# A change to a kernel

A Trainium2 kernel in raw Bass. Each change is traced through the code before it is run; then its result is given, and at the end why.

## The inputs

From the reference program:

~~~python
kernel_name = 'mk_adaln_d2_jaxref_r8_6cb7f1'
~~~

The reference program's inputs, by name, type and shape:

~~~text
L0_attn_x: float32 [8, 1024, 128]
L0_attn_time_decay: float32 [128]
L0_attn_time_first: float32 [128]
L0_attn_time_mix_k: float32 [128]
L0_attn_time_mix_v: float32 [128]
L0_attn_time_mix_r: float32 [128]
L0_attn_Wk: float32 [128, 128]
L0_attn_Wv: float32 [128, 128]
L0_attn_Wr: float32 [128, 128]
L0_attn_Wo: float32 [128, 128]
L0_ffn_centroids: float32 [8, 128]
L0_ffn_w1: float32 [8, 128, 512]
L0_ffn_b1: float32 [8, 512]
L0_ffn_w2: float32 [8, 512, 128]
L0_ffn_b2: float32 [8, 128]
L0_ffn_gamma: float32 [8, 128]
L0_ffn_beta: float32 [8, 128]
L0_c: float32 [8, 128]
L0_wmod: float32 [128, 768]
L1_attn_Wq: float32 [3, 128, 128]
L1_attn_bq: float32 [3, 128]
L1_attn_Wk: float32 [3, 128, 128]
L1_attn_bk: float32 [3, 128]
L1_attn_Wv: float32 [3, 128, 128]
L1_attn_bv: float32 [3, 128]
L1_attn_Wo: float32 [3, 128, 128]
L1_attn_bo: float32 [3, 128]
L1_attn_omega: float32 [3, 8, 4]
L1_attn_ln1_g: float32 [3, 128]
L1_attn_ln1_b: float32 [3, 128]
L1_attn_ln2_g: float32 [3, 128]
L1_attn_ln2_b: float32 [3, 128]
L1_attn_W1: float32 [3, 128, 512]
L1_attn_bf1: float32 [3, 512]
L1_attn_W2: float32 [3, 512, 128]
L1_attn_bf2: float32 [3, 128]
L1_ffn_tile_sigs: float32 [8, 32]
L1_ffn_W: float32 [8, 128, 128]
L1_ffn_b: float32 [8, 128]
L1_c: float32 [8, 128]
L1_wmod: float32 [128, 768]
~~~

## The kernel

This version passes the check below. Parts that the changes do not touch are left out, as marked.

~~~python
from contextlib import ExitStack
import numpy as np
import concourse.bass as bass
from concourse import mybir
F32 = mybir.dt.float32
BF16 = mybir.dt.bfloat16
I32 = mybir.dt.int32
U32 = mybir.dt.uint32
ALU = mybir.AluOpType
ACT = mybir.ActivationFunctionType
AX = mybir.AxisListType.X
P = 128
# ... lines 13 to 94 left out
    def begin(self, step, before=0):
# ... lines 96 to 357 left out
        bank = lambda s, i: k.ps[4 * s + i]
# ... lines 359 to 636 left out
                nc.tensor.matmul(bank(1, R)[:, 0:CPB * PT], cst(k, "before"), picked, start=True, stop=True)
# ... lines 638 to 683 left out
        past, before = (t[:, 0:TABLE * E].rearrange("p (t e) -> p t e", e=E) for t in (past_all, y_all))
# ... lines 685 to 701 left out
        bank = lambda s, i: k.ps[4 * s + i]
# ... lines 703 to 963 left out
                    nc.tensor.matmul(bank(0, N)[:, 0:CPB * E], cst(k, "before"), flat, start=True, stop=True)
# ... lines 965 to 1025 left out
def attention(nc, k, ins, out):
    with ExitStack() as ctx:
# ... lines 1028 to 1095 left out
        bank = lambda s, i: k.psum[:, (4 * s + i) * G:(4 * s + i + 1) * G]
# ... lines 1097 to 1136 left out
        with nc.Block() as block:
# ... lines 1138 to 1582 left out
            def _(pe):
# ... lines 1584 to 1586 left out
                def transposed_input(a):
                    if a.n > 1:
                        pe.wait_ge(hT_taken, a.n - 1)
                    for c in range(GC):
                        pe.wait_ge(*a.input[c])
                        last = nc.tensor.transpose(bank(a.s, 0)[:, c * P:(c + 1) * P], xn[a.t][:, c, :], ident)
                    last.then_inc(xT_ready, 1)
                def values(a):
                    pe.wait_ge(xT_taken, a.n * 2 + XT_PLACED)
                    if a.n > 2:
                        pe.wait_ge(second_added, a.n - 2)
                    mm(bank(a.s, 1), k.wv[:, a.l, :], xT[:], start=True, stop=True).then_inc(kqv_ready, 1)
                def keys(a):
                    mm(bank(a.s, 0), k.w4[:, WK, a.l, :], xT[:], start=True, stop=True).then_inc(kqv_ready, 1)
# ... lines 1601 to 1604 left out
                def values_turned(a):
                    pe.wait_ge(kqv_taken, a.n * 5 + VALUES_IN)
                    for c in range(GC):
                        last = nc.tensor.transpose(bank(a.s, 1)[:, c * P:(c + 1) * P], vT[:, c * P:(c + 1) * P], ident)
                    last.then_inc(vtok_ready, 1)
# ... lines 1610 to 1637 left out
                def scores(p, i, part):
                    if i == 0 and part == 0:
                        pe.wait_ge(sum_taken, p.n + 1)
                        pe.wait_ge(values_placed, p.n * 3 + MASKED)
                        pe.wait_ge(feat_taken, p.n * 4 + KEYS_MASKED)
                    for j in range(4 * part, 4 * part + 4):
                        g = 8 * i + j
                        for h in two:
                            for e in two:
                                last = mm(pair(p.s, 1 - i)[half_of(e), h * G + j * P // 2:h * G + (j + 1) * P // 2],
                                          kb[p.s][half_of(h), g, 2 * e:2 * e + 2, :].rearrange("p b i -> p (b i)"),
                                          qa[p.s][half_of(h), g, 2 * h:2 * h + 2, :].rearrange("p a i -> p (a i)"), start=True, stop=True)
                    if part:
                        last.then_inc(score_ready, 1)
                def carried(p, i):
                    if i == 0:
                        pe.wait_ge(state_ready, p.n + 1)
                        if p.n > 1:
                            pe.wait_ge(hid_taken, (p.n - 1) * FT)
                    else:
                        pe.wait_ge(carried_first, p.n + 1)
                    for j in range(GC):
                        for c in (i, 3 - i):
                            g = 4 * c + j
                            for h in two:
                                last = mm(bank(1 - p.s, 2 + c // 2)[half_of((h + c) % 2), g % 8 * GW:(g % 8 + 1) * GW],
                                          qa[p.s][half_of(h), g, 2 * h:2 * h + 2, :].rearrange("p a i -> p (a i)"),
                                          state[p.s][half_of(h), :, g], start=(i == 0 and j == 0), stop=False, skip_group_check=True)
                    if i == 0:
                        last.then_inc(carried_first, 1)
                def weighed(p, i, part):
                    if part == 0:
                        pe.wait_ge(weight_ready, p.n * 2 + i + 1)
                        pe.wait_ge(values_placed, p.n * 3 + BY_BLOCK)
                    for j in range(4 * part, 4 * part + 4):
                        g = 8 * i + j
                        for a in range(HQ):
                            last = mm(bank(1 - p.s, 2 + i)[quad((a + 2 * part) % 4), j * GW:(j + 1) * GW], weights[p.s][:, i, a // 2, j, a % 2, :],
                                      vb[p.s][:, g, a, :, :].rearrange("p b e -> p (b e)"), start=False, stop=True, skip_group_check=True)
                    if part:
                        last.then_inc(out_ready, 1)
                def output_weights(p, i):
                    if p.n == 0 and i == 0:
                        pe.wait_ge(turned_loaded, 32)
                    pe.wait_ge(att_ready, p.n * 2 + i + 1)
                    for c in (2 * i, 2 * i + 1):
                        last = mm(bank(p.s, 1)[:, c * D:(c + 1) * D], attT[:, c * P:(c + 1) * P], (wo_turned if c % 2 else k.w4[:, WO])[:, p.l, :], start=True, stop=True)
                    if i:
                        last.then_inc(wo_ready, 1)
                def middle_turned(p):
                    pe.wait_ge(hn_ready, p.n + 1)
                    for c in range(GC):
                        last = nc.tensor.transpose(bank(p.s, 0)[:, c * P:(c + 1) * P], hn[p.s][:, c, :], ident)
                    last.then_inc(hT_ready, 1)
                def feed_forward_in(f, t):
                    if t == 0:
                        pe.wait_ge(hT_taken, f.n + 1)
                    if t > 1:
                        pe.wait_ge(hid_taken, f.n * FT + t - 1)
                    mm(bank(f.w, 2 + t % 2), k.w1[:, f.l, t * P:(t + 1) * P], hT[:], start=True, stop=True).then_inc(hid_ready, 1)
                def feed_forward_out(f, t):
                    if t == 0:
                        pe.wait_ge(first_added, min(f.n + 2, JOBS))
                    pe.wait_ge(hid_taken, f.n * FT + t + 1)
                    for c in range(GC):
                        last = mm(bank(f.w, 1)[:, c * D:(c + 1) * D], hidden[f.w][:, t, c * P:(c + 1) * P], k.w2[:, f.l, t, :],
                                  start=(t == 0 and c == 0), stop=(t == FT - 1), skip_group_check=True)
                    if t == FT - 1:
                        last.then_inc(ff_ready, 1)
                def tile_turned(i):
                    n, u = unit(i)
                    part = PARTS[u]
                    pe.wait_ge(t_xn_ready, i + 1)
                    if i > 1:
                        pe.wait_ge(t_hT_ready, i - 1)
                    for j, r in enumerate(range(part.start, part.stop)):
                        last = nc.tensor.transpose(t_bank(i)[:, j * P:(j + 1) * P], rows[n][:, r, :], ident)
                    last.then_inc(t_xT_ready, 1)
                def tile_products(i):
                    n, u = unit(i)
                    part = PARTS[u]
                    if i > 1:
                        pe.wait_ge(y_biased, i - 1)
                    pe.wait_ge(weights_ready, 1 if u == 0 else 2)
                    pe.wait_ge(t_hT_ready, i + 1)
                    for j, r in enumerate(range(part.start, part.stop)):
                        for q in range(P // TB):
                            last = mm(y_bank(i)[q * TB:(q + 1) * TB, j * D:(j + 1) * D], t_hT[i % 4][:, j * P + q * TB:j * P + (q + 1) * TB],
                                      t_weights[:, r * (P // TB) + q, :], start=True, stop=True)
                    last.then_inc(y_ready, 1)
                def tiles():
                    for i in range(NB * UNITS):
                        tile_products(i)
# ... lines 1731 to 1765 stand in the diff
                    if a:
                        features(a, p)
                    if p:
                        output_weights(p, 0)
                        output_weights(p, 1)
                    if f:
                        feed_forward_in(f, 3)
                    if a:
                        keys_turned(a)
                    if f:
                        feed_forward_out(f, 0)
                        feed_forward_out(f, 1)
                    if a:
                        sums(a, 0)
                        sums(a, 1)
                        sums(a, 2)
                    if f:
                        feed_forward_out(f, 2)
                    if a:
                        sums(a, 3)
                    if p:
                        middle_turned(p)
                    if f:
                        feed_forward_out(f, 3)
                    if f and not a and not p:
                        tile_turned(0)
                        tile_turned(1)
                for i in SLOTS:
                    slot(job(i), job(i - 1), job(i - 2))
                tiles()
VEC_STEPS = HALVES * 2 * L * (6 + 1 + 1)
POOL_STEPS = HALVES * 2 * (L * (1 + 1) + 2)
def build(nc, ins, out, parts=("mixer", "experts", "attention")):
    with ExitStack() as ctx:
        k = Kept()
        ctx.enter_context(nc.allow_non_contiguous_dma(reason="small parameters that are loaded one channel to a partition"))
        m = k.m = Mem(nc, ctx)
        k.psum = ctx.enter_context(nc.psum_tensor("psum", [P, 8 * G], F32))
        k.ps = [k.psum[:, i * G:(i + 1) * G] for i in range(8)]
        k.stored = m.sem("stored")
        k.const = m.sb("const", [P, NCONST])
        k.zero = m.sb("zero", [P, 1])
        k.x = m.sb("x", [P, NCHUNK, D])
        k.mod = m.sb("mod", [P, 2, 6, NB])
        k.ca1, k.sa1, k.ga1, k.gb1 = (m.sb(f"{r}1_rows", [P, NB, D]) for r in ("ca", "sa", "ga", "gb"))
        k.w4 = m.sb("attn_w", [P, 3, L, D])
        k.wv = m.sb("attn_wv", [P, L, D])
        k.bias_v = m.sb("attn_bias_v", [P, L])
        k.w1 = m.sb("attn_w1", [P, L, FF])
        k.w2 = m.sb("attn_w2", [P, L, FT, D])
        k.bf1 = m.sb("attn_bf1", [P, L, FT])
        k.cols = m.sb("attn_cols", [P, 6, L])
        k.rows = m.sb("attn_rows", [P, 6, L, D])
        k.omega = m.sb("omega", [P, L, P])
        k.tilesT = m.sb("tilesT", [P, PT, D])
        k.tile_pos = m.sb("tile_pos", [P, CPB], U32)
        k.block_tile, k.block_at = m.sb("block_tile", [P, TBLOCKS]), m.sb("block_at", [P, TBLOCKS], I32)
        k.mod_rows = nc.dram_tensor("mod_rows", [2 * 6 * NB, D], F32).ap()
        k.tile_rows = [nc.dram_tensor(f"tile_rows{b}", [TROWS * P, D], F32).ap() for b in range(NB)]
        k.rows_by_queue = [m.sem(f"rows_by_queue{q}") for q in range(TQ)]
        k.rows_by_pool = [m.sem(f"rows_by_pool{q}") for q in range(TQ)]
        with ExitStack() as first:
            m0 = Mem(nc, first)
            k.gb0 = m0.sb("gb0_rows", [P, NB, D])
            k.ew1 = m0.sb("expert_w1", [P, E, FF])
            k.ew2 = m0.sb("expert_w2", [P, E, FT, D])
            k.eb1 = m0.sb("expert_b1", [P, E * FT])
            k.eb2 = m0.sb("expert_b2", [P, E, D])
            k.egamma, k.ebeta, k.centroids = (m0.sb(r, [P, E]) for r in ("expert_gamma", "expert_beta", "centroids"))
            with ExitStack() as mixing:
                m1 = Mem(nc, mixing)
                k.ga0 = m1.sb("ga0_rows", [P, NB, D])
                k.mixed = m1.sb("mixed", [P, 2, 3, D])
                k.woT = m1.sb("woT", [P, D])
                k.choice = m1.sb("choice", [P, CPB, PT])
                k.wv_heads = m1.sb("attn_wv_heads", [P, L, D])
                k.omega_rep = m1.sb("omega_rep", [P, L, M // 2])
                k.w, k.uw, k.nuw, k.first = (m1.sb(r, [P, 1]) for r in ("w", "uw", "nuw", "first"))
                setup(nc, k, ins)
                if "mixer" in parts:
# ... lines 1846 to 1869 left out
~~~

## The check

Each version is built for the chip and then run in the instruction-level simulator with its race detector on. The run must end, and the outputs must be finite and agree with the reference within bounds. A version can fail by a data race, a semaphore race, a deadlock, NaN or inf, wrong values, a read of memory that it has not written, or a refusal by the build. The simulator fills memory that was never written with NaN and refuses most reads of bytes that still belong to an earlier tile.

## Change 1, to the kernel above

~~~diff
--- before.py
+++ after.py
@@ -1731,35 +1731,26 @@
                         if i + 2 < NB * UNITS:
                             tile_turned(i + 2)
                 def slot(a, p, f):
-                    if p:
-                        scores(p, 0, 0)
                     if a:
                         transposed_input(a)
-                    if p:
-                        scores(p, 0, 1)
-                        scores(p, 1, 0)
-                    if a:
                         values(a)
-                    if p:
-                        scores(p, 1, 1)
-                    if a:
                         keys(a)
-                    if p:
-                        carried(p, 0)
-                        weighed(p, 0, 0)
-                    if a:
                         values_turned(a)
-                    if p:
-                        carried(p, 1)
                     if f:
                         feed_forward_in(f, 0)
                     if p:
+                        scores(p, 0, 0)
+                        scores(p, 0, 1)
+                        scores(p, 1, 0)
+                        scores(p, 1, 1)
+                        carried(p, 0)
+                        weighed(p, 0, 0)
+                        carried(p, 1)
                         weighed(p, 0, 1)
+                        weighed(p, 1, 0)
+                        weighed(p, 1, 1)
                     if a:
                         queries(a, p)
-                    if p:
-                        weighed(p, 1, 0)
-                        weighed(p, 1, 1)
                     if f:
                         feed_forward_in(f, 1)
                         feed_forward_in(f, 2)
~~~

### Trace

1. Hunk by hunk, all in `slot(a, p, f)` on PE.
 - `scores(p, 0, 0)`, `scores(p, 0, 1)`, `scores(p, 1, 0)`, `scores(p, 1, 1)` and `carried(p, 0)`, `weighed(p, 0, 0)`, `carried(p, 1)` move below `transposed_input`, `values`, `keys`, `values_turned` and `feed_forward_in(f, 0)`. They touch `pair(p.s, 1 - i)`, `bank(1 - p.s, 2..3)`, `score_ready`, `carried_first` and `weight_ready`.
 - `feed_forward_in(f, 0)` now precedes every score. It touches `bank(f.w, 2)`, `hT_taken` and `hid_ready`.
 - `weighed(p, 1, 0)` and `weighed(p, 1, 1)` move above `queries(a, p)`. They touch `bank(1 - p.s, 3)` and `out_ready`.

2. No call is added or dropped, so every semaphore total per slot is unchanged. `score_ready`, `kqv_ready`, `out_ready` and `hid_ready` each keep their own internal order. No new operand or shape appears.

3. Slot 0 has only `a`, and its calls keep their order. Slot 1 has a.n=1, p.n=0 and no `f`. `values_turned(a)` waits `kqv_taken` ≥ 5 + VALUES_IN, now before any score of job 0. Formerly both `score_ready` increments of job 0 and the wait `weight_ready` ≥ 1 came first. Could the engine that takes the values sit behind a wait on `score_ready`? Its program is left out, so a cycle here is possible but not shown.

4. `weighed(p, 1, 0)` waits `weight_ready` ≥ p.n*2+2, now before `queries(a, p)`. If the engine producing the second weights first takes the queries, a cycle forms. Both `queries` and that engine's order are left out, so this stays open.

5. `carried(p, 0)` writes `bank(1 - p.s, 2)` and 3, with start=True at j=0. `carried(p, 1)` and `weighed` use start=False on the same banks. The relative order carried 0, weighed 0/0, carried 1, weighed 0/1, weighed 1/* is unchanged. The start clears still come first, and per-quadrant bits are not disturbed by this order.

6. Which set of banks is `f.w`? `carried(p, 0)` writes set 1-p.s and guards with `hid_taken` ≥ (p.n-1)*FT, which covers the feed-forward of job p.n-2 and earlier. That guard makes sense if job p.n-2 used set 1-p.s. Since job p.n-2 shares p's parity, w is the opposite of s. For f = job p.n-1, this gives f.w = p.s. A second line agrees: `feed_forward_out(f, 0)` writes `bank(f.w, 1)` after waiting `first_added` ≥ f.n+2 = p.n+1, which protects `output_weights(p, ...)` in `bank(p.s, 1)`.

7. Where do scores land? Each `scores(p, i, ...)` writes columns `h * G + j * P // 2` for h=0,1 and j=0..7, both halves of the partitions. That fills 2·G columns, two whole banks. The two values of i therefore appear to cover the four banks of set p.s, including `bank(p.s, 2)`. The old order points to i=0 using banks 2 and 3: it put `feed_forward_in(f, 0)` after only `weight_ready` ≥ p.n*2+1, which proves just the first scores consumed. `pair` itself is unprinted.

8. Slot 2 is the first with f: a.n=2, p.n=1, f.n=0. `feed_forward_in(f, 0)` waits `hT_taken` ≥ 1, writes `bank(p.s, 2)` and increments `hid_ready` to 1. The reader that fills `hidden[f.w]` then has to read this bank and raise `hid_taken` to 1.

9. Next on PE comes `scores(p, 0, 0)`, with start=True, into that set. Its waits are `sum_taken` ≥ 2, `values_placed` ≥ 3+MASKED and `feat_taken` ≥ 4+KEYS_MASKED. None is `hid_taken`. Could these imply the read is over? They concern job 1's products from the previous slot, whereas the hidden read depends on a matmul just issued. The first `hid_taken` wait that covers f.n=0, t=0 is in `feed_forward_in(f, 2)`, after all scores.

10. PE completes matmuls in program order, but this orders writes only, not another engine's read. The Trainium skill requires guarding PSUM by bank and quadrant, and TensorE writing while ScalarE or VectorE reads there is a collision. The scores can overwrite the hidden product while it is being read. If the reader instead takes the scores first in its own order, the later hidden read gets score data: wrong values.

11. A middle slot (a.n=5, p.n=4, f.n=3) repeats this with sets swapped. The slot whose `a` is absent still has p and f and the same overlap. The slot that has only f is harmless.

12. The lost separation between `feed_forward_in(f, 0)` and the scores of p is the printed fault. A cycle in slot 1 would be met earlier but depends on unseen programs, and wrong values would follow only under one consumer order. The forecast is an unordered PSUM access.

Verdict before the run: it fails with a data race (chance of passing: 4 in 100).

### Result

The version failed with a data race.

~~~text
PsumBankConflict: PSUM bank conflict (core 0): PE WRITE(psum) and the earlier DVE READ(psum) both use PSUM bank 6, partitions 0-31, and nothing orders them: the earlier instruction is DVE instruction #1279 and engine PE is only synchronized with DVE instructions through #1278.
Prior Instruction I-12422 : DVE TensorTensor wait:S[at_sum_ready]>=2 out=[dt.float32@at_state1_set+1:[[624, 128], [1, 4], [4, 4], [17, 36]]] in=[dt.float32@psum_set+2048:[[4096, 128], [512, 4], [1, 144]], dt.float32@const_set+640:[[912, 128], [0, 4], [0, 4], [1, 36]]] op=AluOpType.mult  update:S[at_sum_taken]++1
Current Instruction I-20300 :  PE Matmult wait:S[at_hT_taken]>=1 out=[dt.float32@psum_set+3072:[[4096, 128], [1, 512]]] in=[dt.float32@at_hT_set:[[512, 128], [1, 512]], dt.float32@attn_w1_set:[[1536, 128], [1, 128]]] start_tensor_calc=True stop_tensor_calc=True tile_size=(128, 128) tile_position=(0, 0)  update:S[at_hid_ready]++1
~~~

## Trying a fix

The message pairs PE's `feed_forward_in(f, 0)` (wait `at_hT_taken`>=1, output offset 3072, bank 6) with DVE #1279, which reads banks 4 to 7 from offset 2048, after `at_sum_ready`>=2. That is slot 2: f.n=0, p.n=1, and the read takes job 1's sums. PE is ordered only through #1278. The wait `sum_taken` ≥ p.n+1 = 2 stands in `scores(p, 0, 0)`; the change put that call below `feed_forward_in(f, 0)`. Step 9 names this wait but pursues another overlap. The write must follow `sum_taken` and also the reading of the first scores, which likely share bank 6: `weight_ready` ≥ p.n*2+1 in `weighed(p, 0, 0)` shows that. Placing it after `carried(p, 1)` supplies both. Placing it below `weighed(p, 1, 0)` could close a cycle if the second weights are made after the hidden product is taken.

~~~diff
--- before.py
+++ after.py
@@ -1737,6 +1737,4 @@
                         keys(a)
                         values_turned(a)
-                    if f:
-                        feed_forward_in(f, 0)
                     if p:
                         scores(p, 0, 0)
@@ -1747,4 +1745,7 @@
                         weighed(p, 0, 0)
                         carried(p, 1)
+                    if f:
+                        feed_forward_in(f, 0)
+                    if p:
                         weighed(p, 0, 1)
                         weighed(p, 1, 0)
~~~

PE passes `sum_taken` ≥ 2 and `weight_ready` ≥ 3 before it writes bank 6, so the sums and first scores have been read. No count changes, and the grouped calls of `a` and `p` stay. The run reached slot 2, so `values_turned(a)` ahead of the scores and the second weights ahead of `queries(a, p)` closed no cycle in slot 1. With `f` present, an unseen consumer order could still deadlock or race; that is the remaining risk. Chance of passing: 77 in 100.

The patched version passed the check.

The run confirms that moving the one call removes the race and that the regrouped `a` and `p` calls finish; the patched version was not run on a chip. It cures the fault and gives up one part of the change, the early `feed_forward_in(f, 0)`, which again follows `carried(p, 1)`. The cycle feared for a place below `weighed(p, 1, 0)` is a guess at left-out lines, and no printed run shows it. The try's claim that `weight_ready` shows the first scores to share bank 6 is also an inference, since `pair` and the engine that makes the weights are left out; the message speaks only of the sums.

## Why change 1 failed

A TensorE write into a PSUM bank must be ordered after another engine's earlier read of that bank in the same quadrant; here a wait on PE gives that order. Before the change, `scores(p, 0, 0)` opened the slot, so its `sum_taken` wait covered `feed_forward_in(f, 0)` as well. That call's own `hT_taken` wait says nothing about the sums.

A chip would be exposed too. The Trainium skill's PSUM page says that a TensorE write and a VectorE read in one bank and quadrant at the same time raise an error, and that the reader mostly gets wrong data.

The trace in hindsight. The forecast was right, but on the wrong pair. Steps 6 and 8 found the bank, call and slot. Step 9 then listed `sum_taken` ≥ 2 but asked only whether it protects the hidden read from later scores; it is the wait that the feed-forward write lost. Step 1's list of what the moved calls touch had already left `sum_taken` out. Step 12 is false: "The lost separation between `feed_forward_in(f, 0)` and the scores of p is the printed fault"; the reported pair is the feed-forward write and DVE's earlier sums read. The scores overlap is likely real but was not reported, rests on unprinted `pair`, and is absent from the patched version. Steps 3 and 4 rested on left-out lines; the patched version keeps both orders, so neither deadlocks in the simulator.

To carry over. When a matmul moves earlier on PE, list the waits inside the calls it now precedes, and ask which previous reader of its PSUM bank each one released, as well as who uses the bank next.
